# Doubling the overflow rows of the slot table, one set per group parity, in a fused scan-attention and top-2 MoE kernel

A Trainium2 kernel in raw Bass, reviewed for correctness before it was run.

## The reference

~~~python
import numpy as np
import jax
import jax.numpy as jnp
def _softmax(x, axis=-1):
    return jax.nn.softmax(x, axis=axis)
def _gelu(x):
    return jax.nn.gelu(x, approximate=True)
def _silu(x):
    return jax.nn.silu(x)
def _sigmoid(x):
    return jax.nn.sigmoid(x)
def _layernorm(x, axis=-1, eps=1e-05):
    m = jnp.mean(x, axis=axis, keepdims=True)
    v = jnp.var(x, axis=axis, keepdims=True)
    return (x - m) / jnp.sqrt(v + eps)
def _scatter_add(tgt, idx, src, axis=0):
    return tgt.at[idx].add(src)
def _segment_sum(src, seg, n):
    return jax.ops.segment_sum(src, seg, n)
kernel_name = 'mk_seq_preln_d1_jaxref_r4_a699bd'
def setup_inputs(seed: int=0):
    np.random.seed(seed)
    _w = jnp.asarray
    def _L0_attn_setup():
        import jax, jax.numpy as jnp
        import numpy as np
        from jax import lax
        DIM = 256
        B, N = (4, 1024)
        def _rmsnorm(x, gamma):
            scale = jnp.asarray(x.shape[-1], x.dtype) ** 0.5
            norm = jnp.sqrt(jnp.sum(x * x, axis=-1, keepdims=True))
            return x / jnp.maximum(norm, 1e-12) * scale * gamma
        key = jax.random.key(seed)
        k1, k2 = jax.random.split(key)
        x = jax.random.normal(k1, (B, N, DIM), dtype=jnp.float32)
        w_qkva = jax.random.normal(k2, (3 * DIM, DIM), dtype=jnp.float32) * DIM ** (-0.5)
        gamma = jnp.ones((DIM,), dtype=jnp.float32)
        return {'x': x, 'w_qkva': w_qkva, 'gamma': gamma}
    _L0_attn_in = _L0_attn_setup()
    def _L0_ffn_setup():
        import jax, jax.numpy as jnp
        import numpy as np
        B, L, M = (4, 512, 256)
        G, E = (8, 8)
        CAP_FACTOR = 2.0
        def _ffn_size(m, widening=8.0):
            f = int(widening * m) * 2 // 3
            return f + (8 - f) % 8
        H = _ffn_size(M)
        def _gating_top2(logits, C):
            Gd, Sd, Ed = logits.shape
            raw = jax.nn.softmax(logits, axis=-1)
            idx1 = jnp.argmax(raw, axis=-1)
            m1 = jax.nn.one_hot(idx1, Ed, dtype=logits.dtype)
            gate1 = jnp.sum(raw * m1, axis=-1)
            rest = raw * (1.0 - m1)
            idx2 = jnp.argmax(rest, axis=-1)
            m2 = jax.nn.one_hot(idx2, Ed, dtype=logits.dtype)
            gate2 = jnp.sum(rest * m2, axis=-1)
            p1 = jnp.cumsum(m1, axis=-2) - m1
            m1 = m1 * (p1 < C).astype(m1.dtype)
            p1 = jnp.sum(p1 * m1, axis=-1)
            m1_flat = jnp.sum(m1, axis=-1)
            m1_count = jnp.sum(m1, axis=-2)
            p2 = jnp.cumsum(m2, axis=-2) - m2 + m1_count[:, None, :]
            m2 = m2 * (p2 < C).astype(m2.dtype)
            p2 = jnp.sum(p2 * m2, axis=-1)
            m2_flat = jnp.sum(m2, axis=-1)
            gate1 = gate1 * m1_flat
            gate2 = gate2 * m2_flat
            c1 = (gate1[..., None] * jax.nn.one_hot(idx1, Ed, dtype=jnp.float32))[..., None] * jax.nn.one_hot(p1.astype(jnp.int32), C, dtype=jnp.float32)[:, :, None, :]
            c2 = (gate2[..., None] * jax.nn.one_hot(idx2, Ed, dtype=jnp.float32))[..., None] * jax.nn.one_hot(p2.astype(jnp.int32), C, dtype=jnp.float32)[:, :, None, :]
            combine = (c1 + c2).astype(logits.dtype)
            dispatch = (combine != 0).astype(logits.dtype)
            return (dispatch, combine)
        key = jax.random.key(seed)
        k0, k1, k2, k3, k4 = jax.random.split(key, 5)
        return {'inputs': jax.random.normal(k0, (B, L, M), jnp.float32), 'router_w': jax.random.normal(k1, (M, E), jnp.float32) * 0.02, 'w0_kernel': jax.random.normal(k2, (E, M, H), jnp.float32) * 0.02, 'w1_kernel': jax.random.normal(k3, (E, M, H), jnp.float32) * 0.02, 'wo_kernel': jax.random.normal(k4, (E, H, M), jnp.float32) * 0.02}
    _L0_ffn_in = _L0_ffn_setup()
    _d = {'L0_attn_x': _L0_attn_in['x'], 'L0_attn_w_qkva': _L0_attn_in['w_qkva'], 'L0_attn_gamma': _L0_attn_in['gamma'], 'L0_ffn_router_w': _L0_ffn_in['router_w'], 'L0_ffn_w0_kernel': _L0_ffn_in['w0_kernel'], 'L0_ffn_w1_kernel': _L0_ffn_in['w1_kernel'], 'L0_ffn_wo_kernel': _L0_ffn_in['wo_kernel']}
    _x0 = _d['L0_attn_x']
    _d['L0_attn_x'] = jax.random.normal(jax.random.fold_in(jax.random.key(seed), 1), (8, 1024, 256), dtype=_x0.dtype)
    del _x0
    return _d
def reference(L0_attn_x, L0_attn_w_qkva, L0_attn_gamma, L0_ffn_router_w, L0_ffn_w0_kernel, L0_ffn_w1_kernel, L0_ffn_wo_kernel):
    def _L0_attn_ref(x, w_qkva, gamma):
        import jax, jax.numpy as jnp
        import numpy as np
        from jax import lax
        DIM = 256
        B, N = (4, 1024)
        def _rmsnorm(x, gamma):
            scale = jnp.asarray(x.shape[-1], x.dtype) ** 0.5
            norm = jnp.sqrt(jnp.sum(x * x, axis=-1, keepdims=True))
            return x / jnp.maximum(norm, 1e-12) * scale * gamma
        h = _rmsnorm(x, gamma)
        qkva = jnp.einsum('bnd,ed->bne', h, w_qkva)
        q, kv, a = jnp.split(qkva, 3, axis=-1)
        a = jax.nn.sigmoid(a)
        def binary_operator(e_i, e_j):
            a_i, kv_i = e_i
            a_j, kv_j = e_j
            return (a_j * a_i, a_j * kv_i + kv_j)
        _, y = lax.associative_scan(binary_operator, (a, kv), axis=1)
        return q * y
    def _L0_ffn_ref(inputs, router_w, w0_kernel, w1_kernel, wo_kernel):
        import jax, jax.numpy as jnp
        import numpy as np
        B, L, M = (4, 512, 256)
        G, E = (8, 8)
        CAP_FACTOR = 2.0
        def _ffn_size(m, widening=8.0):
            f = int(widening * m) * 2 // 3
            return f + (8 - f) % 8
        H = _ffn_size(M)
        def _gating_top2(logits, C):
            Gd, Sd, Ed = logits.shape
            raw = jax.nn.softmax(logits, axis=-1)
            idx1 = jnp.argmax(raw, axis=-1)
            m1 = jax.nn.one_hot(idx1, Ed, dtype=logits.dtype)
            gate1 = jnp.sum(raw * m1, axis=-1)
            rest = raw * (1.0 - m1)
            idx2 = jnp.argmax(rest, axis=-1)
            m2 = jax.nn.one_hot(idx2, Ed, dtype=logits.dtype)
            gate2 = jnp.sum(rest * m2, axis=-1)
            p1 = jnp.cumsum(m1, axis=-2) - m1
            m1 = m1 * (p1 < C).astype(m1.dtype)
            p1 = jnp.sum(p1 * m1, axis=-1)
            m1_flat = jnp.sum(m1, axis=-1)
            m1_count = jnp.sum(m1, axis=-2)
            p2 = jnp.cumsum(m2, axis=-2) - m2 + m1_count[:, None, :]
            m2 = m2 * (p2 < C).astype(m2.dtype)
            p2 = jnp.sum(p2 * m2, axis=-1)
            m2_flat = jnp.sum(m2, axis=-1)
            gate1 = gate1 * m1_flat
            gate2 = gate2 * m2_flat
            c1 = (gate1[..., None] * jax.nn.one_hot(idx1, Ed, dtype=jnp.float32))[..., None] * jax.nn.one_hot(p1.astype(jnp.int32), C, dtype=jnp.float32)[:, :, None, :]
            c2 = (gate2[..., None] * jax.nn.one_hot(idx2, Ed, dtype=jnp.float32))[..., None] * jax.nn.one_hot(p2.astype(jnp.int32), C, dtype=jnp.float32)[:, :, None, :]
            combine = (c1 + c2).astype(logits.dtype)
            dispatch = (combine != 0).astype(logits.dtype)
            return (dispatch, combine)
        Bb, Ll, Mm = inputs.shape
        S = Bb * Ll // G
        x = inputs.reshape(G, S, Mm)
        logits = jnp.einsum('GSM,ME->GSE', x, router_w)
        cap = int(CAP_FACTOR * S / E)
        C = (cap + 3) // 4 * 4
        dispatch, combine = _gating_top2(logits, C)
        expert_inputs = jnp.einsum('GSEC,GSM->EGCM', dispatch, x)
        layer_w0 = jnp.einsum('EGCM,EMH->EGCH', expert_inputs, w0_kernel)
        layer_w1 = jnp.einsum('EGCM,EMH->EGCH', expert_inputs, w1_kernel)
        hidden = jax.nn.gelu(layer_w0, approximate=True) * layer_w1
        expert_outputs = jnp.einsum('EGCH,EHM->EGCM', hidden, wo_kernel)
        out = jnp.einsum('EGCM,GSEC->GSM', expert_outputs, combine)
        return out.reshape(Bb, Ll, Mm)
    x = L0_attn_x
    x = x + _L0_attn_ref(_layernorm(x, axis=-1), L0_attn_w_qkva, L0_attn_gamma)
    x = x + _L0_ffn_ref(_layernorm(x, axis=-1), L0_ffn_router_w, L0_ffn_w0_kernel, L0_ffn_w1_kernel, L0_ffn_wo_kernel)
    return x
_drawn_inputs = setup_inputs
def setup_inputs(seed=0):
    import zlib
    import numpy as np
    out = dict(_drawn_inputs(seed))
    spreads = {'L0_attn_gamma': (1.0, 0.2)}
    factors = {'L0_ffn_router_w': 8.0,
     'L0_ffn_w0_kernel': 8.0,
     'L0_ffn_w1_kernel': 8.0,
     'L0_ffn_wo_kernel': 8.0}
    for name, (base, spread) in spreads.items():
        noise = np.random.default_rng([zlib.crc32(name.encode()), seed]).standard_normal(out[name].shape)
        drawn = base * np.exp(spread * noise) if base else spread * noise
        out[name] = jnp.asarray(drawn.astype(out[name].dtype))
    for name, factor in factors.items():
        out[name] = (out[name] * factor).astype(out[name].dtype)
    return out
~~~

## The kernel before

This version failed with a data race:

~~~text
RaceCondition: Single-core race (core 0)
WRITE(slots) without proper synchronization with prior op WRITE(slots) that updates scattered10 to 384, but this WRITE only waited on scattered10 >= 256. Both are SDMA packets (numbered per (queue, engine) ring, over the whole run, in the order their producers registered them): prior is packet #79 on SWDGE queue 0 (qPoolDynamic) engine 0; current is packet #95 on SWDGE queue 0 (qPoolDynamic) engine 0: same ring (engine 0), but no packet from #79 up to (not including) #95 carries DMB or WB, and a bit on the later packet itself orders nothing before it. Remedy: DMB or WB on the earlier packet (o [cut]
Prior Instruction I-1093 :  PL DMACopy out=[dt.float32@slots_set:[[260, 18432], [1, 260]]] in=[dt.float32@rows_set+1820:[[4160, 128], [1, 260]], dt.int32@sloti_set+15:[[32, 128], [1, 1]], R[Pool_last_index_1091]] queue=qPoolDynamic mode=Copy oob_is_err=True cce_op=AluOpType.bypass single_packet=False ant_dge_precooked=False  update:S[scattered10]+=16
Current Instruction I-1146 :  PL DMACopy out=[dt.float32@slots_set:[[260, 18432], [1, 260]]] in=[dt.float32@rows_set+3900:[[4160, 128], [1, 260]], dt.int32@sloti_set+31:[[32, 128], [1, 1]], R[Pool_last_index_1144]] queue=qPoolDynamic mode=Copy oob_is_err=True cce_op=AluOpType.bypass single_packet=False ant_dge_precooked=False  update:S[scattered11]+=16
~~~

Parts that the change does not touch are left out, as marked.

~~~python
from contextlib import ExitStack
import numpy as np
import concourse.bass as bass
from concourse import mybir
F32 = mybir.dt.float32
F32R = mybir.dt.float32r
BF16 = mybir.dt.bfloat16
I32 = mybir.dt.int32
ALU = mybir.AluOpType
ACT = mybir.ActivationFunctionType
AXX = mybir.AxisListType.X
P = 128
PREPARE = (5, 7)
LN_EPS = 1e-5
NORM_MIN = 1e-12
SCATTER_SPLIT = 3
FREE_MUL = 2
FREE_DOWN = 3
FREE_ROWS = 2
class Turn:
    def __init__(self, value):
        self.value = value
    def plus(self, n):
        return Turn(self.value + n)
    @property
    def parity(self):
        return self.value % 2
def wait(eng, sem, turn, per, more):
    if turn.value * per + more > 0:
        eng.wait_ge(sem, turn.value * per + more)
class Chain:
    def __init__(self, eng, sem, per):
        self.eng, self.sem, self.per = eng, sem, per
    def begin(self, turn, done=0):
        self.turn, self.n = turn, done
    def link(self, instruction):
        self.n += 1
        instruction.then_inc(self.sem, 1)
        wait(self.eng, self.sem, self.turn, self.per, self.n)
    def end(self):
        assert self.n == self.per, (self.n, self.per)
def lines(ap):
    return ap.rearrange("p (i q c) -> p q i c", q=4, c=4)
def build(nc, x_in, w_qkva, gamma_in, router_in, w0_in, w1_in, wo_in, out):
    G, S, D = x_in.shape
    E, _, H = w0_in.shape
    CAP = (2 * S // E + 3) // 4 * 4
    KD = D // P
    TILES = S // P
    HT = TILES // 2
    T = HT * P
    NCH = 3 * D // P
    HC = -(-H // P)
    HLAST = H - (HC - 1) * P
    ROW = D + 4
    GT1, GT2, EX1, TOK = D, D + 1, D + 2, D + 3
    ESLOTS = G * CAP
    NSLOT = E * ESLOTS
    FT = ESLOTS // T
    FJ = T // P
    BATCH = 2
    NTOK = G * S
    WCOL = 2 * KD * P + D
    STAGES = 4
    XSLOTS = 3
    XG = TILES * D
    LEAD = -(2 * FJ * ROW) % P
    AHEAD = 12
    assert (G, KD, TILES, FT, T, FJ) == (8, 2, 8, 4, 512, 4) and E * 16 <= P
    slots = nc.dram_tensor("slots", [NSLOT + 2 * S, ROW], F32, kind="Internal").ap()
    out_rows = out.rearrange("g s c -> (g s) c")
    with ExitStack() as ctx:
        def sb(name, shape, dt=F32):
            return ctx.enter_context(nc.sbuf_tensor(name, shape, dt))
        def sem(name):
            return ctx.enter_context(nc.semaphore(name))
        ROWS2 = 2 * FJ * ROW
        xring = sb("xring", [P, 2 * XG + ROWS2])
        assert ROWS2 >= XG
        rows = sb("rows", [P, 2, TILES, ROW])
        xn = sb("xn", [P, HT, D])
        def ahead(name):
            sb(name + "_lead", [P, P - AHEAD - 4])
            tile = sb(name, [P, 2 * KD * T + 8], F32R)[:, 4:4 + 2 * KD * T]
            sb(name + "_tail", [P, AHEAD - 4])
            return tile.rearrange("p (b k t) -> p b k t", b=2, k=KD)
        xThi = ahead("xThi")
        xTlo = ahead("xTlo")
        wThi = sb("wThi", [P, KD, 3 * D], F32R)
        wTlo = sb("wTlo", [P, KD, 3 * D], F32R)
        sig = sb("sig", [P, KD, T])
        y = sb("y", [P, 2, KD, T])
        z = sb("z", [P, 2, KD, T])
        x2nT = sb("x2nT", [P, KD, T])
        fill = sb("fill", [P, 2, FJ, ROW])
        sb("lead", [P, LEAD])
        whi = sb("whi", [P, HC, WCOL], F32R)
        wlo = sb("wlo", [P, HC, WCOL], F32R)
        stage = sb("stage", [P, STAGES, WCOL])
        hhi = sb("hhi", [P, 3, T], F32R)
        hlo = sb("hlo", [P, 3, T], F32R)
        ident = sb("ident", [P, P])
        before = sb("before", [P, P], BF16)
        ones = sb("ones", [P, P], BF16)
        router = sb("router", [P, KD, E])
        gamma = sb("gamma", [P, KD])
        halves = sb("halves", [P, 2, HT])
        rank = sb("rank", [P, E])
        dump = sb("dump", [P, 2 * TILES])
        tokid = sb("tokid", [P, TILES])
        expert_no = sb("expert_no", [P, 1])
        st1 = sb("st1", [P, 2, HT, 6])
        mv1 = sb("mv1", [P, 2, HT, 2])
        ve1 = sb("ve1", [P, 2, HT])
        sc1 = sb("sc1", [P, 2, 2, HT])
        nb1 = sb("nb1", [P, 2, 2, HT])
        st2 = sb("st2", [P, 2, HT, 6])
        mv2 = sb("mv2", [P, 2, HT, 2])
        ve2 = sb("ve2", [P, 2, HT])
        sc2 = sb("sc2", [P, 2, HT])
        nb2 = sb("nb2", [P, 2, HT])
        mx = sb("mx", [P, TILES])
        dl = sb("dl", [P, TILES, E])
        ex = sb("ex", [P, TILES, E])
        sm = sb("sm", [P, TILES])
        rs = sb("rs", [P, TILES])
        raw = sb("raw", [P, TILES, E])
        eq = sb("eq", [P, TILES, E])
        gate = sb("gate", [P, 2, TILES])
        top = sb("top", [P, 2, TILES])
        mask = sb("mask", [P, 2, TILES + 1, E], BF16)
        cnt1 = sb("cnt1", [P, E])
        pos = sb("pos", [P, 2, TILES, E])
        psel = sb("psel", [P, 2, TILES])
        slotf = sb("slotf", [P, 2, TILES])
        sloti = sb("sloti", [P, 2, 2, TILES], I32)
        gsel = sb("gsel", [P, 2, FJ])
        gslot = sb("gslot", [P, 2, FJ])
        wraw = rows[:, 0].rearrange("p j c -> p (j c)")[:, 0:NCH * D].rearrange("p (c d) -> p c d", c=NCH)
        rows2 = xring[:, 2 * XG:2 * XG + ROWS2].rearrange("p (b j c) -> p b j c", b=2, j=FJ)
        ysb = xring[:, 0:2 * FJ * D].rearrange("p (b j c) -> p b j c", b=2, j=FJ)
        gel = sig
        hf = y[:, 0]
        bank = [ctx.enter_context(nc.psum_tensor(f"bank{i}", [P, 512], F32)) for i in range(8)]
        tA = bank[0:2]
        pa, pkv, pq = bank[2], bank[3], bank[4]
        tC = bank[5:7]
        lg = bank[7][:, 0:TILES * E]
        cum = bank[7][:, 128:128 + 2 * (TILES + 1) * E].rearrange("p (k t e) -> p k t e", k=2, e=E)
        tot = cum[:, 0, TILES, :]
        tr = bank[0]
        yb = [bank[4], bank[1]]
        def in_drain(e, t):
            return e == 0 and t < 2
        def up_gate(e, t, hc):
            return bank[2] if (HC * t + hc) % 2 == 0 or in_drain(e, t) else bank[6]
        def up_value(e, t, hc):
            return bank[3] if (HC * t + hc) % 2 == 0 or in_drain(e, t) else bank[5]
        def bank_user(e, t, hc):
            c = HC * t + hc
            return c - 1 if in_drain(e, t) or (e, t, hc) == (0, 2, 0) else c - 2
        x_loaded = [sem(f"x_loaded{h}") for h in range(2)]
        consts_loaded = sem("consts_loaded")
        wq_loaded = sem("wq_loaded")
        consts_made = sem("consts_made")
        fill_made = sem("fill_made")
        emptied = sem("emptied")
        prefilled = [sem(f"prefilled{i}") for i in range(2)]
        wq_t = sem("wq_t")
        wq_hi = sem("wq_hi")
        wq_lo = sem("wq_lo")
        consts_raw = sem("consts_raw")
        stats_chain1 = sem("stats_chain1")
        stats_chain2 = sem("stats_chain2")
        choose_chain = sem("choose_chain")
        place_chain = sem("place_chain")
        gate_chain = sem("gate_chain")
        stats1 = sem("stats1")
        pow1 = sem("pow1")
        fac1 = sem("fac1")
        norm1 = sem("norm1")
        t1 = sem("t1")
        split_hi = sem("split_hi")
        split_lo = sem("split_lo")
        a_done = sem("a_done")
        kv_done = sem("kv_done")
        q_done = sem("q_done")
        sig_done = sem("sig_done")
        scan_done = sem("scan_done")
        z_done = sem("z_done")
        back = sem("back")
        x1_done = sem("x1_done")
        stats2 = sem("stats2")
        pow2 = sem("pow2")
        fac2 = sem("fac2")
        norm2 = sem("norm2")
# ... lines 197 to 236 left out
        SCATTERED = 16 * 2 * HT
        def wait_scattered(eng, g, h):
            if g.value >= 2:
                eng.wait_ge(scattered[h][g.parity], SCATTERED * (g.value // 2))
        def live(i, ahead):
            return 0 <= i.value + ahead < G
# ... lines 243 to 263 left out
        def _(sync):
# ... lines 265 to 287 left out
            def empty_slots(t, batches):
                tile_slots = slots[0:NSLOT, :].rearrange("(e t p j) c -> e t p j c", e=E, t=FT, j=FJ)
                for q in batches:
                    wait(sync, prefilled[q % 2], t, 16 * E // 2, 16 * BATCH * (q // 2))
                    for e in range(q * BATCH, (q + 1) * BATCH):
                        sync.dma_start(tile_slots[e, bass.ds(t.value, 1)].rearrange("o p j c -> p (o j) c"),
                                       fill[:, t.value // 2, :, :]).then_inc(prefilled[q % 2], 16)
            def slots_are_empty(t):
                for filled in prefilled:
                    wait(sync, filled, t, 16 * E // 2, 16 * E // 2)
                sync.sem_inc(emptied, 2)
            load_x(Turn(0), 0)
            load_x(Turn(0), 1)
            sync.dma_start(wraw, w_qkva.rearrange("(c p) d -> p c d", p=P)).then_inc(wq_loaded, 16)
            sync.dma_start(gamma[:, :], gamma_in.rearrange("(k p) -> p k", p=P),
                           allow_slow_non_contiguous=True).then_inc(consts_loaded, 16)
            sync.dma_start(router[:, :, :], router_in.rearrange("(k p) e -> p k e", p=P)).then_inc(consts_loaded, 16)
            load_x(Turn(1), 0)
            load_x(Turn(1), 1)
            for hc in range(STAGES):
                weight_loads(sync, 0, hc)
            sync.wait_ge(fill_made, 1)
            load_x(Turn(2), 0)
            load_x(Turn(2), 1)
            batches = range(E // BATCH)
            empty_slots(Turn(0), batches)
            first_weights(STAGES, STAGES + 2)
            empty_slots(Turn(1), batches[0:2])
            first_weights(STAGES + 2, 2 * STAGES)
            empty_slots(Turn(1), batches[2:4])
            def step(i):
                for h in range(2):
                    if i.value < G + 1:
                        store_x1(i.plus(-1), h)
                    if i.value + 2 < G:
                        load_x(i.plus(2), h)
            slots_are_empty(Turn(0))
            step(Turn(1))
            first_weights(2 * STAGES, HC)
            for m in range(1, FT - 1):
                step(Turn(m * 2))
                slots_are_empty(Turn(m))
                empty_slots(Turn(m + 1), batches[0:2])
                step(Turn(m * 2 + 1))
                empty_slots(Turn(m + 1), batches[2:4])
            slots_are_empty(Turn(FT - 1))
            step(Turn(G - 2))
            def load_rows(e, t):
                sync.wait_ge(rows_free, FT * e + t + 1)
                for h in range(2):
                    for p in range(2):
                        sync.wait_ge(scattered[h][p], SCATTERED * (t + 1))
                src = slots[0:NSLOT, :].rearrange("(e s) c -> e s c", e=E)[bass.ds(e, 1), t * T:(t + 1) * T, :]
                sync.dma_start(rows2[:, t % 2], src.rearrange("o (p j) c -> p (o j) c", p=P)).then_inc(
                    rows_loaded[t % 2], 16)
            last_there = G - 1 - (G - 1 - 2) % XSLOTS
            for h in range(2):
                sync.wait_ge(x1_stored[h], 16 * (last_there + 1))
            sync.wait_ge(norm2, 2 * (last_there + 1))
            load_rows(0, 0)
            load_rows(0, 1)
            for i in range(G - 1, G + 1):
                step(Turn(i))
            sync.wait_ge(w_split0, HC)
            def expert(e, last):
                for t in range(FT):
                    if t < FT - 1 and (e, t) != (0, 0):
                        load_rows(e, t + 1)
                    elif t == FT - 1 and not last:
                        load_rows(e + 1, 0)
                        for hc in range(HC):
                            sync.wait_ge(w_split, HC * e + HC + chunk_before(hc) + 1)
                            weight_loads(sync, e + 1, hc)
            experts(sync, expert)
        @block.gpsimd
        def _(pool):
            pool.sem_inc(rows_free, FREE_ROWS)
            pool.memset(ident[:, :], 0.0).then_inc(consts_raw, 1)
            pool.memset(before[:, :], 1.0).then_inc(consts_raw, 1)
            pool.wait_ge(consts_raw, 2)
            pool.affine_select(out=ident[:, :], in_=ident[:, :], compare_op=ALU.not_equal, fill=1.0, base=0,
                               pattern=[[-1, P]], channel_multiplier=1)
            pool.affine_select(out=before[:, :], in_=before[:, :], compare_op=ALU.is_gt, fill=0.0, base=0,
                               pattern=[[1, P]], channel_multiplier=-1)
            pool.memset(halves[:, :, :], -0.5)
            pool.memset(ones[:, :], 1.0)
            pool.memset(fill[:, :, :, 0:TOK], 0.0)
            pool.iota(fill[:, 0, :, TOK].bitcast(I32), pattern=[[1, FJ]], base=NTOK - T, channel_multiplier=FJ)
            pool.iota(fill[:, 1, :, TOK].bitcast(I32), pattern=[[1, FJ]], base=0,
                      channel_multiplier=FJ).then_inc(fill_made, 1)
            pool.iota(rank[:, :], pattern=[[-1, E]], base=E, channel_multiplier=0,
                      allow_small_or_imprecise_dtypes=True)
            pool.iota(dump[:, :], pattern=[[P, 2 * TILES]], base=NSLOT, channel_multiplier=1,
                      allow_small_or_imprecise_dtypes=True)
            pool.iota(tokid[:, :], pattern=[[P, TILES]], base=0, channel_multiplier=1,
                      allow_small_or_imprecise_dtypes=True)
            pool.memset(mask[:, :, TILES, :], 0.0)
            pool.memset(expert_no[:, :], 0.0).then_inc(consts_made, 1)
            def first_weights(hc):
                pool.wait_ge(w_hi0, hc + 1)
                pool.tensor_tensor(wlo[:, hc, :], stage[:, hc % STAGES, :], whi[:, hc, :].bitcast(F32),
                                   ALU.subtract).then_inc(w_split0, 1)
            def powers1(g):
                wait(pool, stats1, g, 1, 1)
                flat = [a.rearrange("p h j -> p (h j)") for a in (sc1[:, g.parity], ve1[:, :, :], halves[:, :, :])]
                pool.tensor_tensor(flat[0], flat[1], flat[2], ALU.pow).then_inc(pow1, 1)
            def powers2(g, h):
                wait(pool, stats2, g, 2, h + 1)
                pool.tensor_tensor(sc2[:, h, :], ve2[:, h, :], halves[:, 0, :], ALU.pow).then_inc(pow2, 1)
            def scatter(g, a, b):
                if a == 0:
                    wait(pool, emptied, g, 1, 2 - g.parity)
                    wait(pool, norm2, g, 2, 2)
                    wait(pool, routed, g, 1, 1)
                for t in range(a, b):
                    for k in range(2):
                        pool.indirect_dma_start(
                            slots[:, :], bass.IndirectOffsetOnAxis(sloti[:, g.parity, k, t:t + 1], 0),
                            rows[:, g.parity, t, :], None).then_inc(scattered[t // HT][g.parity], 16)
            def step(i):
                A, C, Dg, late = (live(i, n) for n in (1, -1, -2, -3))
                first = first_chunks.get(i.value, ())
                if i.value == -2:
                    pool.wait_ge(consts_made, 1)
                if late:
                    scatter(i.plus(-3), SCATTER_SPLIT, HT)
                if i.value <= 1 and A:
                    powers1(i.plus(1))
                if late:
                    scatter(i.plus(-3), HT, HT + 1)
                if C:
                    powers2(i.plus(-1), 0)
                if i.value > 1 and A:
                    powers1(i.plus(1))
                for hc in first[0:len(first) // 2]:
                    first_weights(hc)
                if late:
                    scatter(i.plus(-3), HT + 1, TILES)
                if C:
                    powers2(i.plus(-1), 1)
                for hc in first[len(first) // 2:]:
                    first_weights(hc)
                if Dg:
                    scatter(i.plus(-2), 0, SCATTER_SPLIT)
            pipeline(step)
            scatter(Turn(G - 3), SCATTER_SPLIT, TILES)
            powers2(last_group, 0)
            powers2(last_group, 1)
            for h in range(2):
                pool.wait_ge(x1_stored[h], 16 * G)
            def expert(e, last):
                for t in range(FT):
                    if (e, t) == (0, 0):
                        scatter(before_last, 0, SCATTER_SPLIT)
                    for j in range(FJ):
                        pool.wait_ge(y_read, FT * FJ * e + FJ * t + j + 1 + FJ)
                        idx = rows2[:, t % 2, j, TOK:TOK + 1].bitcast(I32)
                        pool.indirect_dma_start(out_rows, bass.IndirectOffsetOnAxis(idx, 0),
                                                ysb[:, t % 2, j, :], None, compute_op=ALU.add).then_inc(added, 16)
                    pool.wait_ge(added, 16 * FJ * FT * e + 16 * FJ * (t + 1))
                    pool.sem_inc(rows_free, 1)
                    if (e, t) == (0, 0):
                        scatter(before_last, SCATTER_SPLIT, TILES)
                        scatter(last_group, 0, TILES)
            experts(pool, expert)
        @block.scalar
        def _(act):
            act.sem_inc(y_read, FJ)
            act.wait_ge(consts_made, 1)
            act.activation(nb2[:, 0, 0:1], halves[:, 0, 0:1], ACT.Sigmoid)
            def sigmoid(g, h, ch):
                wait(act, a_done, g, 4, 2 * h + ch + 1)
                act.activation(sig[:, ch, :], pa[:, :], ACT.Sigmoid).then_inc(sig_done, 1)
            def normalise1(g, h):
                wait(act, fac1, g, 1, 1)
                wait(act, t1, g, 2, h)
                for j in range(HT):
                    last = act.activation(xn[:, j, :], xslot(g, h, j), ACT.Identity,
                                          bias=nb1[:, g.parity, h, j:j + 1], scale=sc1[:, g.parity, h, j:j + 1])
                last.then_inc(norm1, 1)
            def split1(g, h):
# ... lines 469 to 473 left out
            def normalise2(g, h):
                wait(act, fac2, g, 2, h + 1)
                wait_scattered(act, g, h)
                for j in range(HT):
                    last = act.activation(rows[:, g.parity, h * HT + j, 0:D], xslot(g, h, j), ACT.Identity,
                                          bias=nb2[:, h, j:j + 1], scale=sc2[:, h, j:j + 1])
                last.then_inc(norm2, 1)
# ... lines 481 to 599 left out
        def _(dve):
# ... lines 601 to 605 left out
            MIN_VAR = LN_EPS * NORM_MIN ** 2 / D
# ... lines 607 to 619 left out
            def factors1(g):
                wait(dve, pow1, g, 1, 1)
                dve.scalar_tensor_tensor(out=nb1[:, g.parity], in0=mv1[:, :, :, 0], scalar=-1.0, in1=sc1[:, g.parity],
                                         op0=ALU.mult, op1=ALU.mult).then_inc(fac1, 1)
            def split1(g, h, k):
# ... lines 625 to 628 left out
            def scan(g, h, ch):
# ... lines 630 to 632 left out
                dve.tensor_tensor_scan(y[:, h, ch, :], sig[:, ch, :], pkv[:, :],
                                       0.0 if h == 0 else y[:, 0, ch, T - 1:T], ALU.mult, ALU.add).then_inc(scan_done, 1)
            def outputs(g, h, ch):
                n = 2 * h + ch + 1
# ... lines 637 to 640 left out
            def residual(g, h, m):
                wait(dve, back, g, 2, h + 1)
                at = xslot(g, h, 2 * m, 2)
                ins = dve.tensor_tensor(at, at, tC[m][:, :], ALU.add)
                if m == 1:
                    ins.then_inc(x1_done, 1)
# ... lines 647 to 657 left out
            def variance2(g, h):
                wait(dve, stats_chain2, g, 4, 2 * h + 2)
                dve.tensor_scalar(ve2[:, h, :], mv2[:, h, :, 1], LN_EPS, None, ALU.add).then_inc(stats2, 1)
            def factors2(g, h):
                wait(dve, pow2, g, 2, h + 1)
                dve.scalar_tensor_tensor(out=nb2[:, h, :], in0=mv2[:, h, :, 0], scalar=-1.0, in1=sc2[:, h, :],
                                         op0=ALU.mult, op1=ALU.mult).then_inc(fac2, 1)
            def over_experts(ap):
                return ap.unsqueeze(2).to_broadcast([P, TILES, E])
            def flat(ap):
                return ap.rearrange("p t e -> p (t e)")
            lg3 = lg.rearrange("p (t e) -> p t e", e=E)
            ranks = rank[:, :].unsqueeze(1).to_broadcast([P, TILES, E])
            first_mask, second_mask = mask[:, 0, 0:TILES, :], mask[:, 1, 0:TILES, :]
            def choose(g, a, b):
                for n in range(a, b):
                    choice(g, n)
            def choice(g, n):
                k, p = (0, raw) if n < 10 else (1, ex)
                if n == 0:
                    wait(dve, logits, g, 2, 2)
                elif n == 2:
                    wait(dve, exps, g, 1, 1)
                else:
                    wait(dve, choose_chain, g, 14, 1 if n == 1 else n - 1)
                if n == 0:
                    dve.reduce_max(mx[:, :], lg3, AXX).then_inc(choose_chain, 1)
                elif n == 1:
                    dve.tensor_tensor(dl[:, :, :], lg3, over_experts(mx[:, :]), ALU.subtract).then_inc(shifted, 1)
                elif n == 2:
                    dve.reduce_sum(sm[:, :], ex[:, :, :], AXX).then_inc(choose_chain, 1)
                elif n == 3:
                    dve.reciprocal(rs[:, :], sm[:, :]).then_inc(choose_chain, 1)
                elif n == 4:
                    dve.tensor_tensor(raw[:, :, :], ex[:, :, :], over_experts(rs[:, :]), ALU.mult).then_inc(choose_chain, 1)
                elif n in (5, 11):
                    dve.reduce_max(gate[:, k, :], p[:, :, :], AXX).then_inc(choose_chain, 1)
                elif n in (6, 12):
                    dve.tensor_tensor(eq[:, :, :], p[:, :, :], over_experts(gate[:, k, :]),
                                      ALU.is_equal).then_inc(choose_chain, 1)
                elif n in (7, 13):
                    dve.tensor_tensor(dl[:, :, :], eq[:, :, :], ranks, ALU.mult).then_inc(choose_chain, 1)
                elif n in (8, 14):
                    dve.reduce_max(top[:, k, :], dl[:, :, :], AXX).then_inc(choose_chain, 1)
                elif n == 9:
                    dve.tensor_tensor(first_mask, dl[:, :, :], over_experts(top[:, 0, :]),
                                      ALU.is_equal).then_inc(choose_chain, 1)
                elif n == 10:
                    dve.scalar_tensor_tensor(out=flat(ex[:, :, :]), in0=flat(first_mask), scalar=0.0,
                                             in1=flat(raw[:, :, :]), op0=ALU.is_equal,
                                             op1=ALU.mult).then_inc(choose_chain, 1)
                else:
                    dve.tensor_tensor(second_mask, dl[:, :, :], over_experts(top[:, 1, :]),
                                      ALU.is_equal).then_inc(masks, 1)
            def place(g, a, b):
                for n in range(a, b):
                    placing(g, n)
            def placing(g, n):
                row = rows[:, g.parity]
                row_gates = row[:, :, GT1:GT2 + 1].rearrange("p t k -> p k t")
                if n == 0:
                    wait(dve, counted, g, 1, 1)
                    dve.tensor_scalar(cnt1[:, :], tot, float(CAP), None, ALU.min).then_inc(place_chain, 1)
                elif n == 1:
                    dve.tensor_tensor(pos[:, 0, :, :], cum[:, 0, 0:TILES, :], first_mask, ALU.mult)
                elif n == 2:
                    wait(dve, place_chain, g, 7, 1)
                    dve.tensor_tensor(pos[:, 1, :, :], cum[:, 1, 0:TILES, :],
                                      cnt1[:, :].unsqueeze(1).to_broadcast([P, TILES, E]),
                                      ALU.add).then_inc(cum_read, 1)
                elif n == 3:
                    wait(dve, cum_read, g, 1, 1)
                    dve.tensor_tensor(pos[:, 1, :, :], pos[:, 1, :, :], second_mask, ALU.mult).then_inc(place_chain, 1)
                elif n == 4:
                    wait(dve, place_chain, g, 7, 2)
                    dve.reduce_sum(psel[:, :, :].rearrange("p k t -> p (k t)"),
                                   pos[:, :, :, :].rearrange("p k t e -> p (k t) e"), AXX).then_inc(place_chain, 1)
                elif n == 5:
                    wait(dve, place_chain, g, 7, 3)
                    for h in range(2):
                        wait_scattered(dve, g, h)
                    dve.scalar_tensor_tensor(out=row_gates, in0=psel[:, :, :], scalar=float(CAP), in1=gate[:, :, :],
                                             op0=ALU.is_lt, op1=ALU.mult).then_inc(place_chain, 1)
                elif n == 6:
                    dve.scalar_tensor_tensor(out=slotf[:, :, :], in0=top[:, :, :], scalar=-float(ESLOTS),
                                             in1=psel[:, :, :], op0=ALU.mult, op1=ALU.add).then_inc(place_chain, 1)
                elif n == 7:
                    wait(dve, place_chain, g, 7, 5)
                    dve.scalar_tensor_tensor(out=slotf[:, :, :].rearrange("p k t -> p (k t)"),
                                             in0=slotf[:, :, :].rearrange("p k t -> p (k t)"),
                                             scalar=float(E * ESLOTS + g.value * CAP), in1=dump[:, :],
                                             op0=ALU.add, op1=ALU.subtract).then_inc(place_chain, 1)
                elif n == 8:
                    wait(dve, place_chain, g, 7, 6)
                    dve.scalar_tensor_tensor(out=slotf[:, :, :], in0=row_gates, scalar=0.0, in1=slotf[:, :, :],
                                             op0=ALU.not_equal, op1=ALU.mult).then_inc(place_chain, 1)
                elif n == 9:
                    wait(dve, place_chain, g, 7, 7)
                    dve.tensor_tensor(sloti[:, g.parity].rearrange("p k t -> p (k t)"),
                                      slotf[:, :, :].rearrange("p k t -> p (k t)"), dump[:, :], ALU.add)
                elif n == 10:
                    dve.tensor_scalar(row[:, :, EX1], top[:, 0, :], -1.0, float(E), ALU.mult, ALU.add)
                else:
                    dve.tensor_scalar(row[:, :, TOK].bitcast(I32), tokid[:, :], float(g.value * S), None,
                                      ALU.add).then_inc(routed, 1)
            def projection_weights():
                for k in range(KD):
                    for m, (a, b) in enumerate(((0, 512), (512, NCH * P))):
                        dve.wait_ge(wq_hi, 2 * k + m + 1)
                        dve.tensor_tensor(wTlo[:, k, a:b], bank[2 + 2 * k + m][:, 0:b - a],
                                          wThi[:, k, a:b].bitcast(F32), ALU.subtract).then_inc(wq_lo, 1)
            def gates(e, t):
                p = t % 2
                dve.wait_ge(rows_loaded[p], 16 * FT // 2 * e + 16 * (t // 2 + 1))
                dve.scalar_tensor_tensor(out=gsel[:, 0, :], in0=rows2[:, p, :, EX1], scalar=expert_no[:, :],
                                         in1=rows2[:, p, :, GT1], op0=ALU.is_equal, op1=ALU.mult)
                in_gate.begin(Turn(e), t)
                in_gate.link(dve.scalar_tensor_tensor(out=gsel[:, 1, :], in0=rows2[:, p, :, EX1],
                                                      scalar=expert_no[:, :], in1=rows2[:, p, :, GT2],
                                                      op0=ALU.not_equal, op1=ALU.mult))
                dve.tensor_tensor(gslot[:, p, :], gsel[:, 0, :], gsel[:, 1, :], ALU.add).then_inc(gate_done, 1)
            def prepare(e, t, k):
                p = t % 2
                dve.wait_ge(fx_hi, KD * FT * e + KD * t + k + 1)
                dve.tensor_tensor(xTlo[:, p, k, :], tr[:, :], xThi[:, p, k, :].bitcast(F32),
                                  ALU.subtract).then_inc(fx_lo, 1)
            def first_steps():
                statistics1(Turn(0), 0)
                spread1(Turn(0), 0)
                statistics1(Turn(0), 1)
                spread1(Turn(0), 1)
                variance1(Turn(0))
                factors1(Turn(0))
                projection_weights()
                dve.wait_ge(consts_loaded, 32)
                for k in range(KD):
                    split1(Turn(0), 0, k)
                statistics1(Turn(1), 0)
                spread1(Turn(1), 0)
            def step(i):
                S, A, B, C, Dg = (live(i, n) for n in (2, 1, 0, -1, -2))
                first, ahead, back1, back2 = i.plus(2), i.plus(1), i.plus(-1), i.plus(-2)
                if C:
                    residual(back1, 0, 0)
                    residual(back1, 0, 1)
                if A:
                    statistics1(ahead, 1)
                if Dg:
                    choose(back2, 0, 1)
                if A:
                    spread1(ahead, 1)
                    variance1(ahead)
                if Dg:
                    choose(back2, 1, 2)
                if C:
                    for j in range(HT):
                        statistics2(back1, 0, j)
                    spread2(back1, 0)
                    variance2(back1, 0)
                scan(i, 0, 0)
                if A:
                    factors1(ahead)
                outputs(i, 0, 0)
                if Dg:
                    choose(back2, 2, 3)
                if C:
                    factors2(back1, 0)
                if Dg:
                    choose(back2, 3, 4)
                split1(i, 1, 0)
                if Dg:
                    choose(back2, 4, 5)
                split1(i, 1, 1)
                if Dg:
                    choose(back2, 5, 6)
                scan(i, 0, 1)
                if Dg:
                    choose(back2, 6, 7)
                if C:
                    residual(back1, 1, 0)
                if Dg:
                    choose(back2, 7, 8)
                if C:
                    residual(back1, 1, 1)
                if Dg:
                    choose(back2, 8, 9)
                outputs(i, 0, 1)
# ... lines 845 to 938 left out
            def expert(e, last):
                for t in range(FT):
                    fetch = t == FT - 1 and not last
                    for hc in range(HC):
# ... lines 943 to 955 left out
                        elif hc == PREPARE[0] and not last:
                            in_gate.begin(Turn(e), FT)
                            in_gate.link(dve.tensor_scalar(expert_no[:, :], expert_no[:, :], 1.0, None, ALU.add))
                            gates(e + 1, 0)
                        if hc in PREPARE and (t < FT - 1 or not last):
# ... lines 961 to 968 left out
        def _(pe):
            pe.sem_inc(down, FREE_DOWN)
            pe.wait_ge(consts_made, 1)
            PARTS = ((0, 0), (0, 1), (1, 0))
# ... lines 973 to 1012 left out
            def transpose2(g, h):
# ... lines 1014 to 1018 left out
                for j in range(HT):
                    for k in range(KD):
                        last = pe.transpose(tC[k][:, j * P:(j + 1) * P], rows[:, g.parity, h * HT + j, k * P:(k + 1) * P], ident[:, :])
                last.then_inc(t2, 1)
            def route(g, h):
# ... lines 1024 to 1180 left out
_INS = ["L0_attn_x", "L0_attn_w_qkva", "L0_attn_gamma", "L0_ffn_router_w", "L0_ffn_w0_kernel", "L0_ffn_w1_kernel",
        "L0_ffn_wo_kernel"]
def kernel(**inputs):
# ... lines 1184 to 1189 left out
    for name in _INS:
        a = _np.ascontiguousarray(inputs[name])
        arrays[f"in_{name}"] = a
        args.append(nc.dram_tensor(f"in_{name}", a.shape, _mybir.dt.from_np(a.dtype), kind="ExternalInput").ap())
    out = nc.dram_tensor("out_0", arrays["in_L0_attn_x"].shape, F32, kind="ExternalOutput").ap()
# ... lines 1195 to 1198 left out
~~~

## The change

Every token scatters two copies of its row into `slots`. A copy whose expert is over capacity goes to a spare row past `NSLOT` instead. The change gives even and odd groups separate spare rows, so scatters of neighbouring groups can stay in flight together without writing the same bytes. `slots` grows to `NSLOT + 4 * S` rows, `dump` gains a parity axis, and the slot arithmetic picks `dump[:, g.parity]`.

~~~diff
--- before.py
+++ after.py
@@ -66,9 +66,9 @@
     XG = TILES * D
     LEAD = -(2 * FJ * ROW) % P
     AHEAD = 12
     assert (G, KD, TILES, FT, T, FJ) == (8, 2, 8, 4, 512, 4) and E * 16 <= P
-    slots = nc.dram_tensor("slots", [NSLOT + 2 * S, ROW], F32, kind="Internal").ap()
+    slots = nc.dram_tensor("slots", [NSLOT + 4 * S, ROW], F32, kind="Internal").ap()
     out_rows = out.rearrange("g s c -> (g s) c")
     with ExitStack() as ctx:
         def sb(name, shape, dt=F32):
             return ctx.enter_context(nc.sbuf_tensor(name, shape, dt))
@@ -105,9 +105,9 @@
         router = sb("router", [P, KD, E])
         gamma = sb("gamma", [P, KD])
         halves = sb("halves", [P, 2, HT])
         rank = sb("rank", [P, E])
-        dump = sb("dump", [P, 2 * TILES])
+        dump = sb("dump", [P, 2, 2 * TILES])
         tokid = sb("tokid", [P, TILES])
         expert_no = sb("expert_no", [P, 1])
         st1 = sb("st1", [P, 2, HT, 6])
         mv1 = sb("mv1", [P, 2, HT, 2])
@@ -376,9 +376,9 @@
             pool.iota(fill[:, 1, :, TOK].bitcast(I32), pattern=[[1, FJ]], base=0,
                       channel_multiplier=FJ).then_inc(fill_made, 1)
             pool.iota(rank[:, :], pattern=[[-1, E]], base=E, channel_multiplier=0,
                       allow_small_or_imprecise_dtypes=True)
-            pool.iota(dump[:, :], pattern=[[P, 2 * TILES]], base=NSLOT, channel_multiplier=1,
+            pool.iota(dump[:, :, :].rearrange("p g t -> p (g t)"), pattern=[[P, 4 * TILES]], base=NSLOT, channel_multiplier=1,
                       allow_small_or_imprecise_dtypes=True)
             pool.iota(tokid[:, :], pattern=[[P, TILES]], base=0, channel_multiplier=1,
                       allow_small_or_imprecise_dtypes=True)
             pool.memset(mask[:, :, TILES, :], 0.0)
@@ -744,18 +744,18 @@
                 elif n == 7:
                     wait(dve, place_chain, g, 7, 5)
                     dve.scalar_tensor_tensor(out=slotf[:, :, :].rearrange("p k t -> p (k t)"),
                                              in0=slotf[:, :, :].rearrange("p k t -> p (k t)"),
-                                             scalar=float(E * ESLOTS + g.value * CAP), in1=dump[:, :],
+                                             scalar=float(E * ESLOTS + g.value * CAP), in1=dump[:, g.parity],
                                              op0=ALU.add, op1=ALU.subtract).then_inc(place_chain, 1)
                 elif n == 8:
                     wait(dve, place_chain, g, 7, 6)
                     dve.scalar_tensor_tensor(out=slotf[:, :, :], in0=row_gates, scalar=0.0, in1=slotf[:, :, :],
                                              op0=ALU.not_equal, op1=ALU.mult).then_inc(place_chain, 1)
                 elif n == 9:
                     wait(dve, place_chain, g, 7, 7)
                     dve.tensor_tensor(sloti[:, g.parity].rearrange("p k t -> p (k t)"),
-                                      slotf[:, :, :].rearrange("p k t -> p (k t)"), dump[:, :], ALU.add)
+                                      slotf[:, :, :].rearrange("p k t -> p (k t)"), dump[:, g.parity], ALU.add)
                 elif n == 10:
                     dve.tensor_scalar(row[:, :, EX1], top[:, 0, :], -1.0, float(E), ALU.mult, ALU.add)
                 else:
                     dve.tensor_scalar(row[:, :, TOK].bitcast(I32), tokid[:, :], float(g.value * S), None,
~~~

## The check

The check is the build for the chip, then a run in the instruction-level simulator with its race detector on. The run must end, and the outputs must be finite and agree with the reference within bounds. The ways it can end:

A. it passes
B. a data race: two accesses to the same memory (SBUF, PSUM or DRAM) that nothing orders, a PSUM bank conflict among them
C. a semaphore race: a wait that different increments can meet, or an increment or clear that is not ordered with a wait and can change what the wait sees
D. deadlock or hang: instructions wait on each other for ever, whether the build finds the cycle, the simulator stops, or the run times out
E. NaN or inf turns up in an output or on the way
F. wrong values: finite, but they differ from the reference by more than the check allows
G. a read of memory that was never written or still holds another tile's data, or an access out of bounds
H. the build refuses the kernel: no space, an operand or instruction that the hardware rules do not allow, or a check of the builder such as low-precision accumulation
I. the chip stops the program with an error

## The review, before the run

**The reported race.** The prior packet reads `rows_set+1820`, which is 7·260: parity 0, t=7. Its index is `sloti_set+15`: k=1, t=7. The later packet reads `rows_set+3900`, which is 15·260: parity 1, t=7, with index `sloti_set+31`, again k=1, t=7. The prior raises scattered10 to 384 = 3·128, so the groups are 4 and 5. Real slots differ through `g.value * CAP`. Only the shared spare row NSLOT + 15·128 + p can collide, when partition p overflows in both groups.

**Spare rows after the change.**
- The iota writes NSLOT + p + 128·n for n = 0..31. The largest is NSLOT + 4095, and the table has `NSLOT + 4 * S` = 16384 + 4096 = 20480 rows. In bounds.
- Parity 0 takes n = 0..15 and parity 1 takes n = 16..31. Within a group n = 8k + t, so all 16 scatters have separate rows.
- Groups g and g+1 are therefore disjoint.

**Groups g and g+2 share rows, so they need an order.**
- `normalise2` calls `wait_scattered(act, g, h)`, which for g+2 waits for `SCATTERED * (g.value // 2)` on `scattered[h][g.parity]`. That covers all eight DMAs of that half of every earlier group of the parity.
- Its last activation raises `norm2`. `scatter` at `a == 0` does `wait(pool, norm2, g, 2, 2)`, so both halves are covered before the first packet.
- `placing` n == 5 gives the same edge through DVE and `routed`.
- The tail scatters of groups 6 and 7 inside expert (0,0) have opposite parities. Groups 6 and 4, and 7 and 5, are ordered by the same chain.

**Slot arithmetic.** n == 7 subtracts `dump[:, g.parity]`, n == 8 masks by the gate, and n == 9 adds `dump[:, g.parity]` back. Both places use the same parity. All values are integers below 2^24, so fp32 is exact. The slice is `[P, 16]`, matching the flattened `slotf` and `sloti`.

**Initialisation.** The enlarged iota fills all 32 columns through `"p g t -> p (g t)"`. It keeps its place before the `consts_made` increment, so its readers are ordered as before.

**Other accesses to `slots`.** Prefill and `load_rows` use `slots[0:NSLOT, :]`, so spare rows are never read. Prefill precedes scatter: `emptied` must reach 2 for groups 0 and 1, then 4 for groups 2 and 3, and so on. `load_rows` waits for 128·(t+1) on all four semaphores, which is groups 2t and 2t+1.

**Semaphore counts.** Each `scattered[h][p]` gets 8·16 = 128 per group. The next group of that parity cannot start until 128 per earlier group has been observed, so its increments cannot meet an earlier wait. No count changes.

**Output accumulation.** Within one expert tile the real tokens are distinct. Padding in tiles 0 and 1 names the last 512 tokens (group 7), and in tiles 2 and 3 it names tokens 0..511 (group 0). Neither overlaps the tile's own groups. Tiles are separated by the wait on `added`.

**Space and alignment.** `dump` grows by 64 bytes per partition. The listed SBUF tensors sum to about 205,000 bytes. The Trainium skill's SBUF page gives about 208 KiB usable (212,992 bytes). Later tensors move by 64 bytes, which keeps 4-byte operand alignment. The padded `ahead` tiles and `lead` come earlier and do not move.

**Reuse of `rows` and `sloti`.** ACT and DVE both wait for the same-parity scatters before overwriting them. This is unchanged.

**Least trusted.** The previous run stopped at group 5's scatter. The expert phase, with `rows2` and `ysb` laid over `xring`, is not shown to have run after that point. The `rows2` guard looks right: `last_there` = 5, with waits on `x1_stored` and `norm2` for group 5. Much of the ACT and PE expert code is not shown, so a second race could be hidden there.

Chances: A 0.81, B 0.08, C 0.02, D 0.02, E 0.01, F 0.03, G 0.01, H 0.01, I 0.01.

Forecast: A

## The result

The version passed the check. It also gave the right result on a Trainium2 chip.

## Why

**What failed before.** The race message names two writes to `slots` with index columns `sloti_set+15` and `sloti_set+31`. Both are k=1, t=7, one in each parity half.

There are 16 scatters per group and the packets are numbered on engine 0. At one packet per scatter, counted from 0, packet #79 is the last of group 4 and #95 the last of group 5. The prior write takes scattered10 to 384 = 3·128, which agrees: it is the third even group.

The current write knew only scattered10 >= 256. That is what `wait_scattered` demands for group 4, 128·2. Nothing made group 5 wait for scattered10 >= 384, the second half of group 4.

**Why only the spare rows could meet.** A real slot is e·ESLOTS + g·CAP + psel with psel below CAP, so two groups never share one. The old `dump` held the same 16 columns for every group. A token at the same p, t and k that overflowed in two neighbouring groups hit one row.

**What holds now.** The iota gives columns 0..15 to even groups and 16..31 to odd groups. Neighbours write rows at least 2048 − 127 − 1920 = 1 apart, so they are disjoint and need no order.

Groups g and g+2 still share rows, and these are ordered:
- `wait_scattered(act, g, h)` waits for `SCATTERED * (g.value // 2)` on that parity.
- `last.then_inc(norm2, 1)` follows it, once per half.
- `wait(pool, norm2, g, 2, 2)` holds back the first scatter of the group.

For group 6 the demand is 384, which covers groups 0, 2 and 4. For group 7 it covers 1, 3 and 5. The new layout has exactly as many sets of rows as groups that may be in flight.

**Slips that would have broken it (not run).**
- Changing only placing 7 and using `dump[:, 0]` in placing 9 would move every real slot of an odd group down by 2048. ESLOTS is also 2048, so each row would land in the preceding expert's region, and expert 0 would get a negative index.
- Leaving `NSLOT + 2 * S` would put odd groups' overflow past the table; the scatter carries `oob_is_err=True`.
- Keeping the iota to the first `2 * TILES` columns, output and pattern alike, would leave the second half of `dump` unwritten.
- Splitting by parity but dropping the wait in both `normalise2` and placing 5 would, by the code printed, leave the same kind of race open between g and g+2, and would also let `rows` be overwritten while a scatter reads it.

**Spare rows do not reach the output.** Prefill and `load_rows` both use `slots[0:NSLOT, :]`. By reading, the old race wrote rows that nobody reads; the detector refuses it anyway.

**The expert phase.** `load_rows` waits for 128·(t+1) on all four semaphores, which is groups 2t and 2t+1, the groups whose rows lie in tile t. Filler tokens belong to group 7 for tiles 0 and 1 and to group 0 for tiles 2 and 3, and the real tokens of one expert tile are distinct, so the unordered adds of one tile touch different output rows.

**What the evidence settles.** The change touches only the spare rows, the race was on a spare row, and the next run passed. That pins the cause. It does not settle why groups 4 and 5 were the first pair reported. Late second choices are the likeliest to overflow, but which tokens do depends on the data. Nor does it test the expert phase's orderings one by one.

## On a chip

The simulator passed and a chip run gave the right result. The Trainium skill's DMA page says that writes of two DMAs on one engine and queue may finish out of order, so the fix rests on disjoint rows and on semaphore waits, and not on queue order. No run on other inputs, with other overflow patterns, is shown; that the rows stay disjoint for them follows from the code alone.

## The review in hindsight

The review forecast A and was right. The deciding step was decoding the race message into groups 4 and 5, both at k=1, t=7, and concluding "Only the shared spare row NSLOT + 15·128 + p can collide". It then asked the question the change leaves open, "Groups g and g+2 share rows, so they need an order", and closed it with `wait_scattered`, `norm2` and the wait at `a == 0`.

It also checked bounds (4095 against 4096 extra rows), the matching use of `dump[:, g.parity]` in both placing steps, and the byte total of SBUF. These are among the places where the change could have slipped. Its remaining doubt, the expert phase after the point where the earlier run stopped, was reasonable, and the pass answered it for the inputs that were run. No real flaw stands out.

## What to carry to other kernels

When several scatters in flight share a dummy destination, count the groups that may be outstanding at once and give each its own set of rows; then find the wait that orders the reuse of a set. An indirect write to rows nobody reads is still a race to the detector, and order on one queue does not excuse it. When a table gains an index, check together its size, its initialisation, and every place that adds or subtracts it.
